# A change to a kernel

A Trainium2 kernel in raw Bass. Each change is traced through the code before it is run; then its result is given, and at the end why.

## The inputs

The reference program's inputs, by name, type and shape:

~~~text
x: float32 [8, 512, 288]
cond_1152: float32 [8, 288]
L0_cond_P: float32 [288, 64]
L0_cond_W: float32 [2016, 288]
L0_cond_b: float32 [2016]
L1_cond_w_adaln: float32 [288, 1728]
L1_cond_b_adaln: float32 [1728]
L1_cond_w_qkv: float32 [288, 864]
L1_cond_b_qkv: float32 [864]
L1_cond_w_proj: float32 [288, 288]
L1_cond_b_proj: float32 [288]
L1_cond_w_gate: float32 [288, 4]
L1_cond_w1: float32 [4, 288, 1152]
L1_cond_b1: float32 [4, 1152]
L1_cond_w2: float32 [4, 1152, 288]
L1_cond_b2: float32 [4, 288]
~~~

## The kernel

This version passes the check below. Parts that the changes do not touch are left out, as marked.

~~~python
from contextlib import ExitStack
import concourse.bass as bass
from concourse import mybir
F32 = mybir.dt.float32
F32R = mybir.dt.float32r
BF16 = mybir.dt.bfloat16
ALU = mybir.AluOpType
ACT = mybir.ActivationFunctionType
AX = mybir.AxisListType
NB, T, C = 8, 512, 288
NT = T // 128
D = 64
CH = 96
NCH = C // CH
NH = 16
HD = C // NH
HP = 7
MT = 5
MROWS = [HP * HD] * 4 + [2 * C - 4 * HP * HD]
NPAIR = 6
KROWS = NPAIR * HD
NPART = 3
SCALE = HD ** -0.5
NE = 4
HID = 1152
HT = HID // 128
STACK = 96
XW = 256 + STACK
VW = 20
NSQ = 16
NG = NE * NB
# ... lines 32 to 34 left out
UP_DONE, DIAG_DONE = range(1, 3)
def vf_step(piece):
    return 3 + piece * 2 // 3
MODS_AT = tuple(range(19, 31))
GATES_AT = (60, 62)
SQ0 = 31
TAYLOR = [1.0]
for _k in range(1, 12):
    TAYLOR.append(TAYLOR[-1] / _k)
def build(nc, x, condT, P, WT, bU, w_adaln, b_adaln, w_qkv, b_qkv, w_proj, b_proj, w_gate, w1, b1T, w2, b2, out):
    up_d = nc.dram_tensor("up_scratch", (NB, D, D), F32).ap()
    gate_d = nc.dram_tensor("gate_scratch", (NB, 2, C), F32).ap()
    rot_d = nc.dram_tensor("rot_scratch", (NB, D, C), F32).ap()
    mod_d = nc.dram_tensor("mod_scratch", (NB, 128, 12), F32).ap()
    qk_d = nc.dram_tensor("qk_scratch", (2 * NH, NPART, HD, T), BF16).ap()
    xn_d = nc.dram_tensor("xn_scratch", (NB, 128, 5, T), F32).ap()
    with ExitStack() as ctx:
        def sb(name, shape, dt=F32, c=ctx):
            return c.enter_context(nc.sbuf_tensor(name, shape, dt))
        def sem(name):
            return ctx.enter_context(nc.semaphore(name))
        R = [ctx.enter_context(nc.psum_tensor(f"ringR{k}", [128, 512], F32)) for k in range(2)]
        ST = [ctx.enter_context(nc.psum_tensor(f"ringS{k}", [128, 2, 512], F32)) for k in range(2)]
        OB = [ctx.enter_context(nc.psum_tensor(f"bankO{k}", [128, 512], F32)) for k in range(2)]
# ... lines 59 to 72 left out
        wql = sb("wql", [128, 2, 3 * C], F32R, ab)
        bqk = sb("bqk", [128, MT], F32, ab)
        bv = sb("bv", [128, C], F32, ab)
        U = sb("U", [CH, NCH, D], F32, ab)
# ... lines 77 to 79 left out
        A = sb("A", [CH, NCH, D], F32, a)
        V0 = sb("V0", [CH, D], F32, a)
        a0m = sb("a0m", [CH, 2], F32, a)
        maskge = sb("maskge", [CH, D], F32, a)
        striu = sb("striu", [D, D], F32, a)
        Es = sb("Es", [CH, D], F32, a)
        sc = sb("sc", [CH, 16], F32, a)
        t1 = sb("t1", [CH, D], F32, a)
        cc = sb("cc", [CH, D], F32, a)
        VT = sb("VT", [D, C], F32, a)
        XX = sb("XX", [D, 2, D], F32, a)
        Y = sb("Y", [D, D], F32, a)
        UT = sb("UT", [D, C], F32, a)
        dd = sb("dd", [D, 4], F32, a)
        sT = sb("sT", [CH, NCH, NB], F32, a)
        cT = sb("cT", [CH, NCH, NB], F32, a)
        eT = sb("eT", [CH, NCH, NB], F32, a)
        wad = sb("wad", [CH, NCH, 6 * C], F32, a)
        wad2 = sb("wad2", [CH, NCH, 4, STACK], F32, a)
        bad = sb("bad", [1, 6 * C], F32, a)
        bad2 = sb("bad2", [1, 4, STACK], F32, a)
        modt = sb("modt", [128, NB, 12], F32, a)
        gts = sb("gts", [NB, 2, C], F32, a)
        wts = sb("wts", [CH, 4, NCH, 512], F32, a)
        vf = sb("vf", [NB, D * D], F32, a)
        bUs = sb("bUs", [D, D], F32, a)
        Ab = sb("Ab", [D, NB, D], F32, a)
        A2 = sb("A2", [D, NB, D], F32, a)
        A3 = sb("A3", [D, NB, D], F32, a)
        A4 = sb("A4", [D, NB, D], F32, a)
        Bk = sb("Bk", [D, NB, D], F32, a)
        RR = sb("RR", [D, NB, D], F32, a)
        RT = sb("RT", [D, NB, D], F32, a)
        L = sb("L", [D, NB, D], F32, a)
        rs = sb("rs", [D, NB], F32, a)
        nrm = sb("nrm", [NB, 2], F32, a)
        pw = sb("pw", [NB, 2, NSQ], F32, a)
        fs = sb("fs", [NB, NSQ + 1], F32, a)
        fq = sb("fq", [NB, NSQ], F32, a)
        dg = sb("dg", [NB, NB, NSQ + 1], F32, a)
        fsb = sb("fsb", [D, NB, NSQ + 1], F32, a)
        Gs = sb("Gs", [D, NB, C], F32, a)
        a.close()
        Qs = sb("Qs", [128, NH, T], BF16, ab)
        Ks = sb("Ks", [128, NH, T], BF16, ab)
        PT = sb("PT", [128, 2, NT, T], F32, ab)
        Va = sb("Va", [128, NT, NH, VW], F32, ab)
        xin = sb("xin", [128, NT, C], F32, ab)
        xT = sb("xT", [CH, NCH, T], F32, ab)
        zT = sb("zT", [D, T], F32, ab)
        oTh = sb("oTh", [VW, T], F32, ab)
        st6 = sb("st6", [128, 2, NT, 6], F32, ab)
        mv = sb("mv", [128, 2, NT, 2], F32, ab)
        ve = sb("ve", [128, 2, NT], F32, ab)
        rstd = sb("rstd", [128, 2, NT], F32, ab)
        xh = sb("xh", [128, NT, XW], F32, ab)
        F = sb("F", [128, 3, T], F32, ab)
        prt = sb("prt", [128, 2, NPART, T], BF16, ab)
        Hh = sb("Hh", [128, 3, T], F32R, ab)
        Hl = sb("Hl", [128, 2, T], F32R, ab)
        Nh = sb("Nh", [128, 3, T], F32R, ab)
        Nl = sb("Nl", [128, 2, T], F32R, ab)
        QF = sb("QF", [128, 2, T], F32, ab)
        mx = sb("mx", [128, NT, NH // NT, NT], F32, ab)
        mr = sb("mr", [128, 16], F32, ab)
        mp = sb("mp", [128, NPART, 16], BF16, ab)
        mTs = sb("mTs", [48, 2, 128], BF16, ab)
        rec = sb("rec", [128, 2, NT, 2], F32, ab)
        o = sb("o", [128, NT, C], F32, ab)
        gat = sb("gat", [128, 2, C], F32, ab)
        rot = sb("rot", [D, C], F32, ab)
        modf = sb("modf", [128, 12], F32, ab)
        modn = sb("modn", [128, 12], F32, ab)
        yt = sb("yt", [128, 2, C], F32, ab)
        lg = sb("lg", [128, NT, NE], F32, ab)
        k1 = sb("k1", [128, NT, NE], F32, ab)
        k2 = sb("k2", [128, NT, NE], F32, ab)
        us = sb("us", [128, NT, NE], F32, ab)
        l2 = sb("l2", [128, NT, NE], F32, ab)
        m12 = sb("m12", [128, 4, NT], F32, ab)
        ab.close()
        et = sb("et", [128, 4, C])
        gc = sb("gc", [128, 2, C])
        wr = sb("wr", [128, HT, 3, 128], F32)
        vr = sb("vr", [128, HT, C], F32)
        w1h = sb("w1h", [128, HT, 3, 128], F32R)
        w1l = sb("w1l", [128, HT, 2, 128], F32R)
        w2h = sb("w2h", [128, HT, C], F32R)
        w2l = sb("w2l", [128, HT, C], F32R)
        b1s = sb("b1s", [128, NE * HT])
        xn = sb("xn", [128, 2, 5, T], F32R)
        GF = sb("GF", [128, 3, T])
        Gh = sb("Gh", [128, 3, T], F32R)
        Gl = sb("Gl", [128, 3, T], F32R)
        names = """const ld_P ld_cond ld_wad ld_misc ld_wq ld_bU
 e_silu s_silu p_mods mods p_gates gates mod_out gate_out p_vf vf_ready vf_out up_in expm_pool expm_ps expm_dve expm_act
 p_sq sq_ready rotm p_rot rot_ready rot_out
 qrE qrD sigma upd a0 V_ready XT_ready p_Y Y_ready p_X p_U U_ready
 wq_split dch pch
 kones vones ld_x ld_rot ld_modf ld_modn ld_gat
 xT_ps xT_sb z_ps z_sb delta_ps xrot bst mvf var_eps rstd_f xh_f1 hT_ps hF hHi hLo
 qk_ps qkF qkh qkr qkm qkl v_ps v_sb s_ps smax mparts mT_ps mT_sb st_ps expd av_ps avT tok_ps orec o_sb oT_ps oT_sb proj_ps yg x2_1
 bst2 mvn var_eps2 rstd_n xh_n nT_ps nF nHi nLo xn_out
 gl_ps lgc top g_exp cw_ready cwT_ps cwT_sb b2_ps b2g x2_2
 ld_b1 w_free w_hi w_lo m1_ps gelu ghi glo m2_ps eg acc apart""".split()
        S = {n: sem(n) for n in names}
        qin = [sem(f"qk_in_quad{k}") for k in range(4)]
        wraw = [sem(f"w_raw{t}") for t in range(HT)]
        ld_wt = [sem(f"ld_wt{k}") for k in range(4)]
        parts_out = [sem(f"parts_out{k}") for k in range(2)]
        m_in = [sem(f"max_in{k}") for k in range(2)]
        ld_xn = [sem(f"ld_xn{k}") for k in range(2)]
        ld_gc = [sem(f"ld_gc{k}") for k in range(2)]
        yout = sem("y_stored")
        block = ctx.enter_context(nc.Block())
        def fixed(i, n):
            return isinstance(i, int) and i == n
        def parts_stored(i, m):
            return (i * (3 - m % 2) + (m // 2 + 1)) * NPART * 16
        tok = OB[1][:, 0:NT * 2 * VW].rearrange("p (t s d) -> p t s d", t=NT, s=2)
        def m1_bank(t):
            return (ST[0][:, 0, :], ST[0][:, 1, :], ST[1][:, 0, :])[t % 3]
        def m2_bank(t):
            return (R[0][:], R[1][:], OB[0][:], OB[1][:])[t]
        def behind(i, h, n, first):
            return (i, h - n) if h >= n else None if first else (i - 1, h - n + NH)
        def quad_before(i, h):
            return (i, h // 4 - 1) if h else (i - 1, 3)
        XT_AT, Z_AT, DELTA_AT, NORM_AT, HT_AT, HLO_AT = 1, 3, 5, 6, 7, 10
        QK_AT = {10: (0,), 11: (1,), 12: (2,), 13: (3, 4)}
        V_AT = 9
        OT_AT, NORM2_AT = 11, 15
        PROJ_AT = {12: (0, 1), 14: (2, 3)}
        NT_AT, GATE_AT, CW_AT, B2_AT = 2, 4, 7, 8
        def wait_apart(engine, sem, value):
            engine.wait_ge(sem, value)
            engine.sem_inc(S["apart"], 1)
        def bc(ap, shape):
            return ap.to_broadcast(shape)
        @block.sync
        def _(sp):
            sp.dma_start(A[:], P.rearrange("(t p) d -> p t d", p=CH)).then_inc(S["ld_P"], 16)
            sp.dma_start(cT[:], condT.rearrange("(t p) b -> p t b", p=CH)).then_inc(S["ld_cond"], 16)
            def load_wt(n):
                sp.dma_start(wts[:, n % 4], WT[:, n * 512:(n + 1) * 512].rearrange("(t p) n -> p t n", p=CH))\
                    .then_inc(ld_wt[n % 4], 16)
            for n in range(4):
                load_wt(n)
            sp.dma_start(bUs[:], bU).then_inc(S["ld_bU"], 16)
            for n in range(4, 8):
                sp.wait_ge(S["p_vf"], n - 3)
                load_wt(n)
            sp.dma_start(wad[:], w_adaln.rearrange("(t p) n -> p t n", p=CH)).then_inc(S["ld_wad"], 16)
            sp.dma_start(bad[:], b_adaln.rearrange("(o n) -> o n", o=1)).then_inc(S["ld_wad"], 16)
            for k, s in enumerate((0, 1, 3, 4)):
                for r in range(3):
                    sp.dma_start(wad2[:, :, k, 32 * r:32 * r + 32],
                                 w_adaln[:, s * C + 256:(s + 1) * C].rearrange("(t p) n -> p t n", p=CH)).then_inc(S["ld_wad"], 16)
                    sp.dma_start(bad2[:, k, 32 * r:32 * r + 32],
                                 b_adaln[s * C + 256:(s + 1) * C].rearrange("(o n) -> o n", o=1)).then_inc(S["ld_wad"], 16)
            sp.wait_ge(S["vf_ready"], 8)
            sp.dma_start(up_d.rearrange("b i j -> b (i j)"), vf[:]).then_inc(S["vf_out"], 16)
            sp.wait_ge(S["vf_out"], 16)
            sp.dma_start(Ab[:], up_d.rearrange("b i j -> i b j")).then_inc(S["up_in"], 16)
            sp.dma_start(wqr[:, 0:2, :], w_qkv[0:256, :].rearrange("(t p) n -> p t n", p=128)).then_inc(S["ld_wq"], 16)
            sp.dma_start(wgr[:, 0:2, :], w_gate[0:256, :].rearrange("(t p) n -> p t n", p=128)).then_inc(S["ld_wq"], 16)
            for r in range(3):
                sp.dma_start(wqr[32 * r:32 * r + 32, 2, :], w_qkv[256:C, :]).then_inc(S["ld_wq"], 16)
                sp.dma_start(wgr[32 * r:32 * r + 32, 2, :], w_gate[256:C, :]).then_inc(S["ld_wq"], 16)
            sp.dma_start(wp[:], w_proj.rearrange("(t p) n -> p t n", p=CH)).then_inc(S["ld_misc"], 16)
            sp.dma_start(b2s[:], b2).then_inc(S["ld_misc"], 16)
            for m in range(MT):
                sp.dma_start(bqk[0:MROWS[m], m:m + 1],
                             b_qkv[m * HP * HD:m * HP * HD + MROWS[m]].rearrange("(p o) -> p o", o=1)).then_inc(S["ld_misc"], 16)
            sp.dma_start(bv[:], b_qkv[2 * C:3 * C].partition_broadcast(128)).then_inc(S["ld_misc"], 16)
            sp.dma_start(bp[:], b_proj.partition_broadcast(128)).then_inc(S["ld_misc"], 16)
            sp.wait_ge(S["mods"], 8)
            sp.dma_start(mod_d.rearrange("b p k -> p b k"), modt[:]).then_inc(S["mod_out"], 16)
            sp.wait_ge(S["gates"], 2)
            sp.dma_start(gate_d, gts[:]).then_inc(S["gate_out"], 16)
            sp.wait_ge(S["rot_ready"], 8)
            sp.dma_start(rot_d.rearrange("b d n -> d b n"), Gs[:]).then_inc(S["rot_out"], 16)
            sp.wait_ge(S["rot_out"], 16)
            sp.wait_ge(S["mod_out"], 16)
            sp.wait_ge(S["gate_out"], 16)
            sp.wait_ge(S["wq_split"], 5)
            def load_front(i):
                if not (isinstance(i, int) and i == 0):
                    wait_apart(sp, S["xrot"], i * NT)
                    sp.wait_ge(S["xT_ps"], i * 3)
                    sp.wait_ge(S["delta_ps"], i * NT)
                    wait_apart(sp, S["hF"], i * 3)
                sp.dma_start(xin[:], x[i].rearrange("(t p) c -> p t c", p=128)).then_inc(S["ld_x"], 16)
                sp.dma_start(rot[:], rot_d[i]).then_inc(S["ld_rot"], 16)
                sp.dma_start(modf[:], mod_d[i]).then_inc(S["ld_modf"], 16)
            def load_tail(i):
                if not (isinstance(i, int) and i == 0):
                    wait_apart(sp, S["nF"], i * 3)
                    wait_apart(sp, S["b2g"], i * NT)
                sp.dma_start(modn[:], mod_d[i]).then_inc(S["ld_modn"], 16)
                sp.dma_start(gat[:], gate_d[i].partition_broadcast(128)).then_inc(S["ld_gat"], 16)
            def store_parts(i):
                for m in range(MT):
                    wait_apart(sp, S["qkl"], i * MT + m + 1)
                    n = MROWS[m] // HD
                    for p in range(NPART):
                        sp.dma_start(qk_d[m * HP:m * HP + n, p], prt[0:MROWS[m], m % 2, p, :]).then_inc(parts_out[m % 2], 16)
            def load_quad(i, q):
                if q == 0:
                    sp.wait_ge(parts_out[0], parts_stored(i, 4))
                    wait_apart(sp, parts_out[1], parts_stored(i, 3))
                if not (isinstance(i, int) and i == 0):
                    wait_apart(sp, S["st_ps"], (i - 1) * 32 + 8 * q + 8)
                h = 4 * q
                for stack, base, groups in ((Ks, NH, ((0, 3, 0), (3, 2, 0), (5, 1, 0))), (Qs, 0, None)):
                    if groups:
                        for g, n, p in groups:
                            src = qk_d[base + h:base + h + 4, p:p + n].rearrange("h p d t -> (p d) h t")
                            sp.dma_start(stack[g * HD:(g + n) * HD, h:h + 4, :], src).then_inc(qin[q], 16)
                    else:
                        for g, p in enumerate((0, 0, 0, 1, 1, 2)):
                            src = qk_d[base + h:base + h + 4, p].rearrange("h d t -> d h t")
                            sp.dma_start(stack[g * HD:(g + 1) * HD, h:h + 4, :], src).then_inc(qin[q], 16)
            def load_max(i, q):
                wait_apart(sp, S["mT_sb"], i * 4 + q + 1)
                sp.dma_start(Qs[KROWS:KROWS + NPART, 4 * q:4 * q + 4, :], mTs[:, q % 2, :]).then_inc(m_in[q % 2], 16)
            def store_xn(i):
                sp.wait_ge(S["nHi"], i * 4 + 4)
                wait_apart(sp, S["nLo"], i * 2 + 2)
                sp.dma_start(xn_d[i, :, 0:2, :], Nh[:, 0:2, :].bitcast(F32)).then_inc(S["xn_out"], 16)
                sp.dma_start(xn_d[i, :, 2:4, :], Nl[:].bitcast(F32)).then_inc(S["xn_out"], 16)
                sp.dma_start(xn_d[i, 0:STACK, 4, :], Nh[0:STACK, 2, :].bitcast(F32)).then_inc(S["xn_out"], 16)
            load_front(0)
            store_parts(0)
            for q in range(4):
                load_quad(0, q)
            def sequence(i, first=False, second=False, last=False):
                early = not (first or second)
                if not last:
                    load_front(i + 1)
                if not first:
                    load_max(i - 1, 3)
                    load_quad(i, 2)
                load_max(i, 0)
                if early:
                    store_xn(i - 2)
                if not first:
                    load_quad(i, 3)
                    load_tail(i - 1)
                load_max(i, 1)
                load_max(i, 2)
                if not last:
                    store_parts(i + 1)
                    load_quad(i + 1, 0)
                    load_quad(i + 1, 1)
            def load_expert(e):
                for t in range(HT):
                    if not (isinstance(e, int) and e == 0):
                        wait_apart(sp, S["w_hi"], e * HT * 2)
                        wait_apart(sp, S["w_lo"], e * HT * 3)
                    cols = slice(t * 128, (t + 1) * 128)
                    sp.dma_start(wr[:, t, 0:2, :], w1[e, 0:256, cols].rearrange("(c p) n -> p c n", p=128)).then_inc(wraw[t], 16)
                    for r in range(3):
                        sp.dma_start(wr[32 * r:32 * r + 32, t, 2, :], w1[e, 256:C, cols]).then_inc(wraw[t], 16)
                    sp.dma_start(vr[:, t, :], w2[e, cols, :]).then_inc(wraw[t], 16)
            sequence(0, first=True)
            sequence(1, second=True)
            with sp.Fori(2, NB - 1) as i:
                sequence(i)
            sequence(NB - 1, last=True)
            load_max(NB - 1, 3)
            store_xn(NB - 2)
            load_tail(NB - 1)
            sp.wait_ge(S["st_ps"], NB * 32)
            sp.wait_ge(S["av_ps"], NB * 32)
            sp.wait_ge(S["v_sb"], NB * NT)
            load_expert(0)
            store_xn(NB - 1)
            sp.wait_ge(S["xn_out"], NB * 48)
            sp.wait_ge(S["x2_2"], NB * NT)
            sp.dma_start(b1s[:], b1T).then_inc(S["ld_b1"], 16)
            def group_loads(e, pair, u, peeled=False):
                b = pair * 2 + u
                if not peeled:
                    g1 = e * NB + pair * 2 + (u - 1)
                    wait_apart(sp, S["m1_ps"], g1 * HT)
                    wait_apart(sp, S["eg"], g1 * NT)
                sp.dma_start(xn[:, u, 0:4, :].bitcast(F32), xn_d[b, :, 0:4, :]).then_inc(ld_xn[u], 16)
                sp.dma_start(xn[0:STACK, u, 4, :].bitcast(F32), xn_d[b, 0:STACK, 4, :]).then_inc(ld_xn[u], 16)
                sp.dma_start(gc[:, u, :], gate_d[b, 1, :].partition_broadcast(128)).then_inc(ld_gc[u], 16)
            group_loads(0, 0, 0, peeled=True)
            group_loads(0, 0, 1, peeled=True)
            load_expert(1)
            with sp.Fori(1, NB // 2) as p:
                for u in range(2):
                    group_loads(0, p, u)
            with sp.Fori(1, NE - 1) as e:
                with sp.Fori(0, NB // 2) as p:
                    for u in range(2):
                        group_loads(e, p, u)
                load_expert(e + 1)
            with sp.Fori(0, NB // 2) as p:
                for u in range(2):
                    group_loads(NE - 1, p, u)
            with sp.Fori(0, NB) as b:
                wait_apart(sp, S["acc"], ((NE - 1) * NB) * NT + (b + 1) * NT)
                sp.dma_start(out[b].rearrange("(t p) c -> p t c", p=128), X2[:, b]).then_inc(yout, 16)
            sp.wait_ge(yout, NB * 16)
        @block.gpsimd
        def _(pool):
            chain = [0]
            def link(ins):
                chain[0] += 1
                ins.then_inc(S["pch"], 1)
                pool.wait_ge(S["pch"], chain[0])
            link(pool.memset(ident[:], 0.0))
            link(pool.affine_select(out=ident[:], in_=ident[:], compare_op=ALU.not_equal, fill=1.0, base=0,
                                    pattern=[[-1, 128]], channel_multiplier=1))
            link(pool.tensor_copy(identb[:], ident[:]))
            link(pool.memset(ones[:], 1.0))
            link(pool.memset(nhalf[:], -0.5))
            link(pool.memset(modt[:], 0.0))
            link(pool.memset(maskge[:], 1.0))
            link(pool.affine_select(out=maskge[:], in_=maskge[:], compare_op=ALU.is_ge, fill=0.0, base=0,
                                    pattern=[[-1, D]], channel_multiplier=1))
            link(pool.memset(striu[:], 1.0))
            link(pool.affine_select(out=striu[:], in_=striu[:], compare_op=ALU.is_gt, fill=0.0, base=0,
                                    pattern=[[1, D]], channel_multiplier=-1))
            for t in range(NSQ):
                pool.memset(pw[:, 0, t:t + 1], 2.0 ** t).then_inc(S["pch"], 1)
                pool.memset(pw[:, 1, t:t + 1], 2.0 ** -(t + 1)).then_inc(S["pch"], 1)
            chain[0] += 2 * NSQ
            pool.wait_ge(S["pch"], chain[0])
            pool.memset(sc[:, 15:16], 0.0).then_inc(S["const"], 1)
            pool.wait_ge(S["s_silu"], 2)
            pool.tensor_tensor(sT[:], cT[:], eT[:], ALU.mult).then_inc(S["s_silu"], 1)
            pool.wait_ge(S["up_in"], 16)
            pool.wait_ge(S["ld_bU"], 16)
            pool.tensor_tensor(Ab[:], Ab[:], bc(bUs[:].unsqueeze(1), [D, NB, D]), ALU.add).then_inc(S["expm_pool"], 1)
            pool.wait_ge(S["expm_dve"], FLAGS_DONE)
            pool.tensor_tensor(dg[:], bc(ident[0:NB, 0:NB].unsqueeze(2), [NB, NB, NSQ + 1]),
                               bc(fs[:].unsqueeze(1), [NB, NB, NSQ + 1]), ALU.mult).then_inc(S["expm_pool"], 1)
            pool.wait_ge(S["ld_wq"], 128)
            pool.tensor_copy(wqh[:, 0:2, :], wqr[:, 0:2, :]).then_inc(S["wq_split"], 1)
            pool.tensor_copy(wqh[0:STACK, 2, :], wqr[0:STACK, 2, :]).then_inc(S["wq_split"], 1)
            pool.tensor_copy(wgh[:, 0:2, :], wgr[:, 0:2, :]).then_inc(S["wq_split"], 1)
            pool.tensor_copy(wgh[0:STACK, 2, :], wgr[0:STACK, 2, :]).then_inc(S["wq_split"], 1)
            pool.wait_ge(S["wq_split"], 4)
            link(pool.tensor_tensor(wql[:], wqr[:, 0:2, :], wqh[:, 0:2, :].bitcast(F32), ALU.subtract))
            link(pool.tensor_tensor(wgl[:], wgr[:, 0:2, :], wgh[:, 0:2, :].bitcast(F32), ALU.subtract))
            link(pool.tensor_tensor(wqh[64:96, 2, :], wqr[64:96, 2, :], wqh[64:96, 2, :].bitcast(F32), ALU.subtract))
            pool.tensor_tensor(wgh[64:96, 2, :], wgr[64:96, 2, :], wgh[64:96, 2, :].bitcast(F32), ALU.subtract)\
                .then_inc(S["wq_split"], 1)
            pool.wait_ge(S["sq_ready"], 2 * NSQ)
            pool.tensor_tensor(RT[:], RT[:], bc(ident[0:D, 0:D].unsqueeze(1), [D, NB, D]), ALU.subtract).then_inc(S["rotm"], 1)
            pool.wait_ge(S["rot_out"], 16)
            pool.wait_ge(S["mod_out"], 16)
            pool.wait_ge(S["gate_out"], 16)
            pool.wait_ge(S["p_rot"], NB)
            pool.memset(Ks[96:128], 1.0).then_inc(S["kones"], 1)
            pool.wait_ge(S["kones"], 1)
            pool.memset(Va[:, :, :, HD:HD + 1], 1.0).then_inc(S["vones"], 1)
            pool.wait_ge(S["vones"], 1)
            pool.memset(Va[:, :, :, HD + 1:VW], 0.0).then_inc(S["vones"], 1)
            def eps_pow(i, k, mean_sem, out_sem, chain_sem):
                wait_apart(pool, mean_sem, i * NT + NT)
                pool.tensor_scalar(ve[:, k], mv[:, k, :, 1], 1.0, 1e-6, ALU.mult, ALU.add).then_inc(chain_sem, 1)
                wait_apart(pool, chain_sem, i + 1)
                pool.tensor_tensor(rstd[:, k], ve[:, k], nhalf[:], ALU.pow).then_inc(out_sem, 1)
            def split_front(i):
                for c in range(3):
                    rows = 128 if c < 2 else STACK
                    wait_apart(pool, S["hF"], i * 3 + c + 1)
                    if c == 0 and not fixed(i, 0):
                        wait_apart(pool, S["v_ps"], i * NT)
                    pool.tensor_copy(Hh[0:rows, c, :], F[0:rows, c, :]).then_inc(S["hHi"], 1)
                pool.wait_ge(S["hHi"], i * 4 + 3)
                pool.tensor_tensor(Hh[32:64, 2, :], F[32:64, 2, :], Hh[32:64, 2, :].bitcast(F32), ALU.subtract)\
                    .then_inc(S["hHi"], 1)
                pool.wait_ge(S["hHi"], i * 4 + 4)
            def last_parts(i, tiles=range(MT)):
                for m in tiles:
                    pool.wait_ge(S["qkm"], i * MT + m + 1)
                    pool.tensor_tensor(prt[0:MROWS[m], m % 2, 2, :], QF[0:MROWS[m], m % 2, :],
                                       prt[0:MROWS[m], m % 2, 1, :], ALU.subtract).then_inc(S["qkl"], 1)
            def split_expert(e, tiles=range(HT)):
                for t in tiles:
                    wait_apart(pool, wraw[t], e * 80 + 80)
                    if not (isinstance(e, int) and e == 0):
                        wait_apart(pool, S["m2_ps"], (e * NB - 1) * HT + (t + 1))
                    pool.tensor_copy(w1h[:, t, 0:2, :], wr[:, t, 0:2, :]).then_inc(S["w_hi"], 1)
                    pool.tensor_copy(w1h[0:STACK, t, 2, :], wr[0:STACK, t, 2, :]).then_inc(S["w_free"], 1)
                    pool.tensor_copy(w2h[:, t, :], vr[:, t, :]).then_inc(S["w_hi"], 1)
                    pool.wait_ge(S["w_hi"], e * (2 * HT) + (2 * t + 2))
                    pool.wait_ge(S["w_free"], e * HT + (t + 1))
                    pool.tensor_tensor(w1l[:, t], wr[:, t, 0:2, :], w1h[:, t, 0:2, :].bitcast(F32), ALU.subtract)\
                        .then_inc(S["w_lo"], 1)
                    pool.wait_ge(S["w_lo"], e * (3 * HT) + (3 * t + 1))
                    pool.tensor_tensor(w1h[64:96, t, 2, :], wr[64:96, t, 2, :], w1h[64:96, t, 2, :].bitcast(F32),
                                       ALU.subtract).then_inc(S["w_lo"], 1)
                    pool.wait_ge(S["w_lo"], e * (3 * HT) + (3 * t + 2))
                    pool.tensor_tensor(w2l[:, t, :], vr[:, t, :], w2h[:, t, :].bitcast(F32), ALU.subtract)\
                        .then_inc(S["w_lo"], 1)
            def split_tail(i):
                for c in range(3):
                    rows = 128 if c < 2 else STACK
                    wait_apart(pool, S["nF"], i * 3 + c + 1)
                    if c == 0 and not fixed(i, 0):
                        pool.wait_ge(S["xn_out"], i * 48)
                        wait_apart(pool, S["gl_ps"], i)
                    pool.tensor_copy(Nh[0:rows, c, :], F[0:rows, c, :]).then_inc(S["nHi"], 1)
                pool.wait_ge(S["nHi"], i * 4 + 3)
                pool.tensor_tensor(Nh[32:64, 2, :], F[32:64, 2, :], Nh[32:64, 2, :].bitcast(F32), ALU.subtract)\
                    .then_inc(S["nHi"], 1)
                pool.wait_ge(S["nHi"], i * 4 + 4)
            def sequence(i, first=False, second=False, last=False):
                for h in range(NH):
                    if h == NT_AT and not (first or second):
                        split_tail(i - 2)
                    if h == NORM_AT and not last:
                        eps_pow(i + 1, 0, S["mvf"], S["rstd_f"], S["var_eps"])
                    if h == HT_AT and not last:
                        split_front(i + 1)
                    if h in QK_AT and not last:
                        last_parts(i + 1, QK_AT[h])
                    if h == NORM2_AT and not first:
                        eps_pow(i - 1, 1, S["mvn"], S["rstd_n"], S["var_eps2"])
            eps_pow(0, 0, S["mvf"], S["rstd_f"], S["var_eps"])
            split_front(0)
            last_parts(0)
            sequence(0, first=True)
            sequence(1, second=True)
            with pool.Fori(2, NB - 1) as i:
                sequence(i)
            sequence(NB - 1, last=True)
            split_tail(NB - 2)
            split_expert(0, range(0, 3))
            eps_pow(NB - 1, 1, S["mvn"], S["rstd_n"], S["var_eps2"])
            split_tail(NB - 1)
            split_expert(0, range(3, HT))
            with pool.Fori(1, NE) as e:
                split_expert(e)
        @block.scalar
        def _(act):
            act.wait_ge(S["ld_cond"], 16)
            act.activation(eT[:], cT[:], ACT.Exp, scale=-1.0).then_inc(S["e_silu"], 1)
            def side(k):
                for n in range(8):
                    if k == vf_step(3 * n + 2):
                        act.wait_ge(S["p_vf"], n + 1)
                        act.activation(vf[:, n * 512:(n + 1) * 512], bank[2 + n % 2][0:NB, :], ACT.Copy).then_inc(S["vf_ready"], 1)
                if k == MODS_AT[-1]:
                    act.wait_ge(S["p_mods"], 1)
# ... lines 533 to 580 left out
            act.wait_ge(S["rot_out"], 16)
            act.wait_ge(S["ld_misc"], 16 * (4 + MT))
            act.wait_ge(S["wq_split"], 5)
            def xT_out(i):
                for c in range(NCH):
                    act.wait_ge(S["xT_ps"], i * 3 + c + 1)
                    act.activation(xT[:, c, :], R[c % 2][0:CH, :], ACT.Copy).then_inc(S["xT_sb"], 1)
            def z_out(i):
                act.wait_ge(S["z_ps"], i + 1)
                act.activation(zT[:], R[1][0:D, :], ACT.Copy).then_inc(S["z_sb"], 1)
            def hT_out(i, nosplit=False):
                act.wait_ge(S["ld_modf"], i * 16 + 16)
                for c in range(3):
                    rows = 128 if c < 2 else STACK
                    act.wait_ge(S["hT_ps"], i * 3 + c + 1)
                    if c == 0 and not fixed(i, 0):
                        act.wait_ge(S["hHi"], i * 4)
                        act.wait_ge(S["hLo"], i * 2)
                        if not fixed(i, 1):
                            act.wait_ge(S["nHi"], (i - 2) * 4)
                            act.wait_ge(S["nLo"], (i - 2) * 2)
                    act.activation(F[0:rows, c, :], R[c % 2][0:rows, :], ACT.Identity, scale=modf[0:rows, 3 + c:4 + c],
                                   bias=modf[0:rows, c:c + 1]).then_inc(S["hF"], 1)
            def qk_out(i, tiles=range(MT)):
                for m in tiles:
                    rows = MROWS[m]
                    act.wait_ge(S["qk_ps"], i * MT + m + 1)
                    if m >= 2:
                        act.wait_ge(S["qkl"], i * MT + (m - 1))
                        act.wait_ge(parts_out[m % 2], parts_stored(i, m - 2))
                    elif not fixed(i, 0):
                        act.wait_ge(S["qkl"], i * MT)
                        act.wait_ge(parts_out[m % 2], parts_stored(i - 1, 4 - m % 2))
                    src = R[(m + 1) % 2][0:rows, :]
# ... lines 615 to 617 left out
            def mT_out(i, q):
                act.wait_ge(S["mT_ps"], i * 4 + q + 1)
                if q >= 2 or not fixed(i, 0):
                    act.wait_ge(m_in[q % 2], (i * 2 + q // 2) * 16)
                act.activation(mTs[:, q % 2, :], R[0][0:48, 0:64].bitcast(BF16), ACT.Copy).then_inc(S["mT_sb"], 1)
            def exps(i, h, k):
                act.wait_ge(S["st_ps"], i * 32 + (2 * h + k + 1))
                if h >= 2 or not fixed(i, 0):
                    act.wait_ge(S["av_ps"], i * 32 + (2 * (h - 2) + k + 1))
                act.activation(PT[:, h % 2, 2 * k:2 * k + 2, :], ST[k][:], ACT.Exp, scale=SCALE)\
                    .then_inc(S["expd"], 1)
            def av_out(i, h):
                act.wait_ge(S["av_ps"], i * 32 + (2 * h + 2))
                if h or not fixed(i, 0):
                    act.wait_ge(S["tok_ps"], i * NH + h)
                act.activation(oTh[:], OB[0][0:VW, :], ACT.Copy).then_inc(S["avT"], 1)
            def oT_out(i):
                for c in range(NCH):
                    act.wait_ge(S["oT_ps"], i * 3 + c + 1)
                    act.activation(xT[:, c, :], R[c % 2][0:CH, :], ACT.Copy).then_inc(S["oT_sb"], 1)
# ... lines 638 to 650 left out
            def gate_exp(i):
                act.wait_ge(S["top"], i + 1)
                act.activation(m12[:, 3, :], m12[:, 2, :], ACT.Exp).then_inc(S["g_exp"], 1)
            def cwT_out(i):
                act.wait_ge(S["cwT_ps"], i + 1)
                act.activation(zT[0:NE, :], R[0][0:NE, :], ACT.Copy).then_inc(S["cwT_sb"], 1)
# ... lines 657 to 733 left out
        def _(v):
            chain = [0]
            def link(ins):
                chain[0] += 1
                ins.then_inc(S["dch"], 1)
                v.wait_ge(S["dch"], chain[0])
# ... lines 740 to 745 left out
            def poly(k, dst):
                c = TAYLOR[4 * k:4 * k + 4]
                link(v.tensor_scalar(dst[:], A3[:], c[3], None, ALU.mult))
                link(v.scalar_tensor_tensor(dst[:], A2[:], c[2], dst[:], ALU.mult, ALU.add))
                link(v.scalar_tensor_tensor(dst[:], Ab[:], c[1], dst[:], ALU.mult, ALU.add))
                return v.scalar_tensor_tensor(dst[:], I8, c[0], dst[:], ALU.mult, ALU.add)
            def view8(b):
                return b[0:D].rearrange("p (b j) -> p b j", b=NB)
# ... lines 754 to 781 left out
            def square(t):
                v.wait_ge(S["p_sq"], 2 * t + 2)
                flag = bc(fsb[:, :, t:t + 1].bitcast(mybir.dt.int32), [D, NB, D])
                for dst, src in ((RR, bank[2]), (RT, bank[3])):
                    v.copy_predicated(dst[:], flag, view8(src)).then_inc(S["sq_ready"], 1)
# ... lines 787 to 791 left out
                def signal(ins):
                    chain[0] += 1
                    ins.then_inc(S["dch"], 1)
# ... lines 795 to 843 left out
            def xrot(i):
                v.wait_ge(S["ld_x"], i * 16 + 16)
                for t in range(NT):
                    v.wait_ge(S["delta_ps"], i * NT + t + 1)
                    v.tensor_tensor(X2[:, i, t, :], R[t % 2][:, 0:C], xin[:, t, :], ALU.add).then_inc(S["xrot"], 1)
                for t in range(NT):
                    wait_apart(v, S["xrot"], i * NT + t + 1)
                    v.bn_stats(st6[:, 0, t, :], X2[:, i, t, :]).then_inc(S["bst"], 1)
                for t in range(NT):
                    wait_apart(v, S["bst"], i * NT + t + 1)
                    v.bn_aggr(mv[:, 0, t, :], st6[:, 0, t, :]).then_inc(S["mvf"], 1)
            def normalise(i, k, ready, done):
                v.wait_ge(ready, i + 1)
                for t in range(NT):
                    v.tensor_scalar(xh[:, t, 0:256], X2[:, i, t, 0:256], mv[:, k, t, 0:1], rstd[:, k, t:t + 1],
                                    ALU.subtract, ALU.mult).then_inc(done, 1)
                    last = X2[:, i, t, 256:C]
                    v.tensor_scalar(xh[:, t, 256:XW].rearrange("p (r n) -> p r n", r=3),
                                    bc(last.unsqueeze(1), [128, 3, 32]), mv[:, k, t, 0:1], rstd[:, k, t:t + 1],
                                    ALU.subtract, ALU.mult).then_inc(done, 1)
            def norm_front(i):
                if not fixed(i, 0):
                    v.wait_ge(S["hT_ps"], i * 3)
                    if not fixed(i, 1):
                        v.wait_ge(S["nT_ps"], (i - 2) * 3)
                normalise(i, 0, S["rstd_f"], S["xh_f1"])
            def h_lo(i):
                if not (isinstance(i, int) and i == 0):
                    v.wait_ge(S["v_ps"], i * NT)
                for c in range(2):
                    v.wait_ge(S["hHi"], i * 4 + c + 1)
                    v.tensor_tensor(Hl[:, c, :], F[:, c, :], Hh[:, c, :].bitcast(F32), ALU.subtract).then_inc(S["hLo"], 1)
            def qk_parts(i, tiles=range(MT)):
                for m in tiles:
                    rows, s = MROWS[m], m % 2
                    v.wait_ge(S["qkF"], i * MT + m + 1)
                    v.wait_ge(S["qkh"], i * MT + m + 1)
                    v.tensor_tensor(QF[0:rows, s, :], QF[0:rows, s, :], prt[0:rows, s, 0, :], ALU.subtract)\
                        .then_inc(S["qkr"], 1)
                    v.wait_ge(S["qkr"], i * MT + m + 1)
                    v.tensor_copy(prt[0:rows, s, 1, :], QF[0:rows, s, :]).then_inc(S["qkm"], 1)
            def v_out(i):
                v.wait_ge(S["av_ps"], i * 32)
                for t in range(NT):
                    v.wait_ge(S["v_ps"], i * NT + t + 1)
                    v.tensor_tensor(Va[:, t, :, 0:HD], R[t % 2][:, 0:C].rearrange("p (h d) -> p h d", h=NH),
                                    bv[:].rearrange("p (h d) -> p h d", h=NH), ALU.add).then_inc(S["v_sb"], 1)
            def maxima(i, h):
                q, s = h // 4, h % 4
                for t in range(NT):
                    v.wait_ge(S["s_ps"], i * 64 + (4 * h + t + 1))
                    v.tensor_reduce(mx[:, q, s, t:t + 1], R[t % 2][:], AX.X, ALU.max, negate=True).then_inc(S["smax"], 1)
# ... lines 896 to 910 left out
            def o_out(i, p):
                v.wait_ge(S["tok_ps"], i * NH + 2 * p + 2)
                src = tok
                v.reciprocal(rec[:, p % 2], src[:, :, :, HD]).then_inc(S["orec"], 1)
                v.wait_ge(S["orec"], i * 8 + p + 1)
                if p == 0:
                    v.wait_ge(S["oT_ps"], i * 3)
                v.tensor_tensor(o[:, :, 2 * p * HD:2 * (p + 1) * HD].rearrange("p t (s d) -> p t s d", s=2),
                                src[:, :, :, 0:HD], bc(rec[:, p % 2].unsqueeze(3), [128, NT, 2, HD]), ALU.mult)\
                    .then_inc(S["o_sb"], 1)
            def x2_attn(i, tiles=range(NT)):
                v.wait_ge(S["ld_gat"], i * 16 + 16)
                for pair in range(min(tiles) // 2, max(tiles) // 2 + 1):
                    two, base = (2 * pair, 2 * pair + 1), i * 8 + 4 * pair
                    for t in two:
# ... lines 926 to 933 left out
                    for t in two:
                        wait_apart(v, S["x2_1"], i * NT + t + 1)
                        v.bn_stats(st6[:, 1, t, :], X2[:, i, t, :]).then_inc(S["bst2"], 1)
                for t in range(NT) if max(tiles) == NT - 1 else ():
                    wait_apart(v, S["bst2"], i * NT + t + 1)
                    v.bn_aggr(mv[:, 1, t, :], st6[:, 1, t, :]).then_inc(S["mvn"], 1)
            def norm_tail(i):
                v.wait_ge(S["nT_ps"], i * 3)
                fronts = i + 3 if not isinstance(i, int) else min(i + 3, NB)
                v.wait_ge(S["hT_ps"], fronts * 3)
                normalise(i, 1, S["rstd_n"], S["xh_n"])
            def n_lo(i):
                for c in range(2):
                    v.wait_ge(S["nHi"], i * 4 + c + 1)
                    v.tensor_tensor(Nl[:, c, :], F[:, c, :], Nh[:, c, :].bitcast(F32), ALU.subtract).then_inc(S["nLo"], 1)
            def seq(base, per, done=0):
                n = [done]
                def step(ins):
                    n[0] += 1
                    ins.then_inc(S["lgc"], 1)
                    v.wait_ge(S["lgc"], base * per + n[0])
                return step, n
            NLG = 20
            def first_of(step, mask, eq):
                step(v.tensor_copy(mask[:, :, 0:1], eq[:, :, 0:1]))
                step(v.tensor_scalar(us[:, :, 0:1], eq[:, :, 0:1], -1.0, 1.0, ALU.mult, ALU.add))
                for e in range(1, NE):
                    step(v.tensor_tensor(mask[:, :, e:e + 1], eq[:, :, e:e + 1], us[:, :, 0:1], ALU.mult))
                    if e + 1 < NE:
                        step(v.tensor_tensor(us[:, :, 0:1], us[:, :, 0:1], mask[:, :, e:e + 1], ALU.subtract))
            def first_expert(i):
                step, n = seq(i, NLG)
                v.wait_ge(S["gl_ps"], i + 1)
                step(v.tensor_copy(lg[:], R[0][:, 0:NT * NE].rearrange("p (t e) -> p t e", t=NT)))
                step(v.tensor_reduce(m12[:, 0, :], lg[:], AX.X, ALU.max))
                step(v.tensor_tensor(l2[:], lg[:], bc(m12[:, 0, :].unsqueeze(2), [128, NT, NE]), ALU.is_equal))
                first_of(step, k1, l2)
                assert n[0] == NLG // 2
            def second_expert(i):
                step, n = seq(i, NLG, NLG // 2)
                step(v.scalar_tensor_tensor(l2[:], k1[:], -3.0e38, lg[:], ALU.mult, ALU.add))
                step(v.tensor_reduce(m12[:, 1, :], l2[:], AX.X, ALU.max))
                step(v.tensor_tensor(l2[:], l2[:], bc(m12[:, 1, :].unsqueeze(2), [128, NT, NE]), ALU.is_equal))
                first_of(step, k2, l2)
                v.tensor_tensor(m12[:, 2, :], m12[:, 1, :], m12[:, 0, :], ALU.subtract).then_inc(S["top"], 1)
                assert n[0] == NLG
# ... lines 980 to 992 left out
            def b2_add(i):
                for t in range(NT):
                    v.wait_ge(S["b2_ps"], i * NT + t + 1)
                    v.tensor_tensor(yt[:, t % 2, :], R[(t + 1) % 2][:, 0:C], gat[:, 1, :], ALU.mult).then_inc(S["b2g"], 1)
                    v.wait_ge(S["b2g"], i * NT + t + 1)
                    v.tensor_tensor(X2[:, i, t, :], X2[:, i, t, :], yt[:, t % 2, :], ALU.add).then_inc(S["x2_2"], 1)
# ... lines 999 to 1082 left out
        def _(pe):
# ... lines 1084 to 1162 left out
            def products(dst, lhsT, rhs, done):
                for b in range(NB):
                    last = mm(dst[0:D, b * D:(b + 1) * D], lhsT[:, b, :], rhs[:, b, :], start=True, stop=True)
                last.then_inc(done, 1)
# ... lines 1167 to 1208 left out
            pe.wait_ge(S["wq_split"], 5)
            pe.wait_ge(S["ld_misc"], 16 * (4 + MT))
            read = [None, None]
            def ring(k, done, value):
                if read[k % 2] is not None:
                    pe.wait_ge(*read[k % 2])
                read[k % 2] = (done, value)
                return R[k % 2]
            def transposed(i, src, width, ps, readers):
                for c in range(3):
                    rows = min(width, (XW if width == 128 else C) - c * width)
                    r = ring(c, readers, i * 3 + c + 1)
                    for t in range(NT):
                        last = pe.transpose(r[0:rows, t * 128:(t + 1) * 128], src[:, t, c * width:c * width + rows], ident[:])
                    last.then_inc(ps, 1)
            def split_mm(dst, left, right, n):
                (lh, ll), (rh, rl) = left, right
                k = 0
                for c in range(2):
                    for p, q in ((lh, rh), (ll, rh), (lh, rl)):
                        mm(dst, p(c), q(c), start=(k == 0), stop=False)
                        k += 1
                return mm(dst, lh(2), rh(2), start=False, stop=True)
            def f_xT(i):
                pe.wait_ge(S["ld_x"], i * 16 + 16)
                transposed(i, xin, CH, S["xT_ps"], S["xT_sb"])
            def f_z(i):
                pe.wait_ge(S["xT_sb"], i * 3 + 3)
                r = ring(1, S["z_sb"], i + 1)
                for c in range(NCH):
                    last = mm(r[0:D, :], U[:, c, :], xT[:, c, :], start=(c == 0), stop=(c == NCH - 1))
                last.then_inc(S["z_ps"], 1)
            def f_delta(i):
                pe.wait_ge(S["z_sb"], i + 1)
                pe.wait_ge(S["ld_rot"], i * 16 + 16)
                for t in range(NT):
                    r = ring(t, S["xrot"], i * NT + t + 1)
                    mm(r[:, 0:C], zT[:, t * 128:(t + 1) * 128], rot[:], start=True, stop=True).then_inc(S["delta_ps"], 1)
            def f_hT(i):
                pe.wait_ge(S["xh_f1"], i * 8 + 8)
                transposed(i, xh, 128, S["hT_ps"], S["hF"])
            def f_qk(i, tiles=range(MT)):
                pe.wait_ge(S["hHi"], i * 4 + 4)
                pe.wait_ge(S["hLo"], i * 2 + 2)
                for m in tiles:
                    rows = MROWS[m]
                    cols = slice(m * HP * HD, m * HP * HD + rows)
                    r = ring(m + 1, S["qkh"], i * MT + m + 1)
                    split_mm(r[0:rows, :],
                             (lambda c: wqh[0:128 if c < 2 else STACK, c, cols], lambda c: wql[:, c, cols]),
                             (lambda c: Hh[0:128 if c < 2 else STACK, c, :], lambda c: Hl[:, c, :]), 512)\
                        .then_inc(S["qk_ps"], 1)
            def m_v(i):
                for t in range(NT):
                    tok = slice(t * 128, (t + 1) * 128)
                    r = ring(t, S["v_sb"], i * NT + t + 1)
                    split_mm(r[:, 0:C],
                             (lambda c: Hh[0:128 if c < 2 else STACK, c, tok], lambda c: Hl[:, c, tok]),
                             (lambda c: wqh[0:128 if c < 2 else STACK, c, 2 * C:3 * C], lambda c: wql[:, c, 2 * C:3 * C]), C)\
                        .then_inc(S["v_ps"], 1)
            def m_scores(i, h, t):
                r = ring(t, S["smax"], i * 64 + (4 * h + t + 1))
                mm(r[:], Qs[0:KROWS, h, t * 128:(t + 1) * 128], Ks[0:KROWS, h, :], start=True, stop=True)\
                    .then_inc(S["s_ps"], 1)
            def m_shifted(i, h, k):
                if h % 4 == 0 and k == 0:
                    pe.wait_ge(m_in[h // 4 % 2], (i * 2 + (h // 8 + 1)) * 16)
                if h or not fixed(i, 0):
                    pe.wait_ge(S["expd"], i * 32 + (2 * h - 1 + k))
                for n in range(2):
                    kt = 2 * k + n
                    last = mm(ST[k][:, n, :], Ks[0:KROWS + NPART, h, kt * 128:(kt + 1) * 128], Qs[0:KROWS + NPART, h, :],
                              start=True, stop=True)
                last.then_inc(S["st_ps"], 1)
            def m_av(i, h, k):
                if h == 0 and k == 0:
                    pe.wait_ge(S["v_sb"], i * NT + NT)
                if k == 0 and (h or not fixed(i, 0)):
                    pe.wait_ge(S["avT"], i * NH + h)
                pe.wait_ge(S["expd"], i * 32 + (2 * h + k + 1))
                for kt in (2 * k, 2 * k + 1):
                    last = mm(OB[0][0:VW, :], Va[:, kt, h, :], PT[:, h % 2, kt, :], start=(kt == 0), stop=(kt == NT - 1))
                last.then_inc(S["av_ps"], 1)
            def m_tok(i, h):
                p = h // 2
                if h % 2 == 0 and (p or not fixed(i, 0)):
                    pe.wait_ge(S["o_sb"], i * 8 + p)
                wait_apart(pe, S["avT"], i * NH + (h + 1))
                for t in range(NT):
                    last = pe.transpose(tok[:, t, h % 2, :], oTh[:, t * 128:(t + 1) * 128], ident[0:VW, 0:VW])
                last.then_inc(S["tok_ps"], 1)
            def m_mT(i, q):
                pe.wait_ge(S["mparts"], i * 16 + 4 * q + 4)
                r = ring(0, S["mT_sb"], i * 4 + q + 1)
                pe.sem_inc(S["apart"], 1)
                pe.transpose(r[0:48, 0:64].bitcast(BF16), mp[:].rearrange("p k n -> p (k n)"), identb[:])\
                    .then_inc(S["mT_ps"], 1)
            def t_oT(i):
                pe.wait_ge(S["o_sb"], i * 8 + 8)
                transposed(i, o, CH, S["oT_ps"], S["oT_sb"])
            def t_proj(i, tiles=range(NT)):
                pe.wait_ge(S["oT_sb"], i * 3 + 3)
                for t in tiles:
                    r = ring(t, S["yg"], i * 8 + (4 * (t // 2) + t % 2 + 1))
                    for c in range(NCH):
                        last = mm(r[:, 0:C], xT[:, c, t * 128:(t + 1) * 128], wp[:, c, :], start=(c == 0), stop=(c == NCH - 1))
                    last.then_inc(S["proj_ps"], 1)
            def t_nT(i):
                pe.wait_ge(S["xh_n"], i * 8 + 8)
                transposed(i, xh, 128, S["nT_ps"], S["nF"])
            def t_gate(i):
                pe.wait_ge(S["nHi"], i * 4 + 4)
                pe.wait_ge(S["nLo"], i * 2 + 2)
                r = ring(0, S["lgc"], i * 20 + 1)
                for t in range(NT):
                    tok = slice(t * 128, (t + 1) * 128)
                    last = split_mm(r[:, t * NE:(t + 1) * NE],
                                    (lambda c: Nh[0:128 if c < 2 else STACK, c, tok], lambda c: Nl[:, c, tok]),
                                    (lambda c: wgh[0:128 if c < 2 else STACK, c, :], lambda c: wgl[:, c, :]), NE)
                last.then_inc(S["gl_ps"], 1)
            def t_cwT(i):
                pe.wait_ge(S["cw_ready"], i * 6 + 6)
                r = ring(0, S["cwT_sb"], i + 1)
                for t in range(NT):
                    last = pe.transpose(r[0:NE, t * 128:(t + 1) * 128], lg[:, t, :], ident[:])
                last.then_inc(S["cwT_ps"], 1)
            def t_b2(i):
                pe.wait_ge(S["cwT_sb"], i + 1)
                for t in range(NT):
                    r = ring(t + 1, S["b2g"], i * NT + t + 1)
                    mm(r[:, 0:C], zT[0:NE, t * 128:(t + 1) * 128], b2s[:], start=True, stop=True).then_inc(S["b2_ps"], 1)
            def sequence(i, first=False, second=False, last=False):
                for h in range(NH):
                    st, av, tk = (behind(i, h, n, first) for n in (8, 10, 11))
                    if h % 4 == 0:
                        pe.wait_ge(qin[h // 4], (i + 1) * 144)
                    if av:
                        m_av(*av, 0)
# ... lines 1347 to 1428 left out
                def hidden(t):
                    pe.wait_ge(S["w_lo"], e * (3 * HT) + 3 * (t + 1))
                    if later or t >= 3:
                        pe.wait_ge(S["gelu"], g * HT + (t - 2))
                    split_mm(m1_bank(t),
                             (lambda c: w1h[0:128 if c < 2 else STACK, t, c, :], lambda c: w1l[:, t, c, :]),
                             (lambda c: xn[:, u, c, :] if c < 2 else xn[0:STACK, u, 4, :], lambda c: xn[:, u, 2 + c, :]), 512)\
                        .then_inc(S["m1_ps"], 1)
                def combine(t):
                    pe.wait_ge(S["glo"], g * HT + (t + 1))
                    if t == 0 and later:
                        pe.wait_ge(S["eg"], g * NT)
                    for m in range(NT):
                        tok = slice(m * 128, (m + 1) * 128)
                        dst = m2_bank(m)[:, 0:C]
                        mm(dst, Gh[:, t % 3, tok], w2h[:, t, :], start=(t == 0), stop=False)
                        mm(dst, Gh[:, t % 3, tok], w2l[:, t, :], start=False, stop=False)
                        last = mm(dst, Gl[:, t % 3, tok], w2h[:, t, :], start=False, stop=(t == HT - 1))
                    last.then_inc(S["m2_ps"], 1)
# ... lines 1448 to 1461 left out
def kernel(**inputs):
# ... lines 1463 to 1466 left out
    W = get("L0_cond_W")
    iu, ju = _np.triu_indices(D, k=1)
    WT = _np.zeros((C, D * D), W.dtype)
# ... lines 1470 to 1480 left out
    args = [nc.dram_tensor(f"in_{k}", a.shape, F32, kind="ExternalInput").ap() for k, a in arrays.items()]
    y = nc.dram_tensor("out_y", (NB, T, C), F32, kind="ExternalOutput").ap()
# ... lines 1483 to 1486 left out
~~~

## The check

Each version is built for the chip and then run in the instruction-level simulator with its race detector on. The run must end, and the outputs must be finite and agree with the reference within bounds. A version can fail by a data race, a semaphore race, a deadlock, NaN or inf, wrong values, a read of memory that it has not written, or a refusal by the build. The simulator fills memory that was never written with NaN and refuses most reads of bytes that still belong to an earlier tile.

## Change 1, to the kernel above

~~~diff
--- before.py
+++ after.py
@@ -278,8 +278,11 @@
                     wait_apart(sp, S["b2g"], i * NT)
                 sp.dma_start(modn[:], mod_d[i]).then_inc(S["ld_modn"], 16)
                 sp.dma_start(gat[:], gate_d[i].partition_broadcast(128)).then_inc(S["ld_gat"], 16)
-            def store_parts(i):
-                for m in range(MT):
+            def store_parts(i, tiles=range(MT)):
+                if 0 in tiles and not fixed(i, 0):
+                    for q in range(4):
+                        wait_apart(sp, qin[q], i * 144)
+                for m in tiles:
                     wait_apart(sp, S["qkl"], i * MT + m + 1)
                     n = MROWS[m] // HD
                     for p in range(NPART):
@@ -327,9 +330,11 @@
                     load_quad(i, 3)
                     load_tail(i - 1)
                 load_max(i, 1)
+                if not last:
+                    store_parts(i + 1, (0, 1))
                 load_max(i, 2)
                 if not last:
-                    store_parts(i + 1)
+                    store_parts(i + 1, (2, 3, 4))
                     load_quad(i + 1, 0)
                     load_quad(i + 1, 1)
             def load_expert(e):
~~~

### Trace

1. Hunk 1: `store_parts` gains `tiles`. When tile 0 is included and the batch is not fixed 0, it waits for `qin[q] >= i * 144` on all four quads and bumps `apart`. The loop now runs over `tiles`. Hunk 2: in `sequence`, tiles 0 and 1 of batch i+1 are stored before `load_max(i, 2)`, and tiles 2, 3, 4 after it. Touched: `qk_d`, `prt`, `parts_out`, `qin`, `mTs`, and SP's issue order.

2. Can the new count be met? One `load_quad` issues three K groups and six Q groups, nine DMAs of 16, so 144. In `sequence(0)` the call is `store_parts(1, (0, 1))` and waits for 144; quads 0 to 3 of batch 0 were issued before `sequence(0)`. At i=4 the wait is 720: quads 0 and 1 of batch 4 came from `sequence(3)`, and quads 2 and 3 are issued earlier in `sequence(4)`. At i=6 it is 1008. At i=7 `last` skips the stores. `store_parts(0)` skips the waits through `fixed(0, 0)`, and the (2, 3, 4) call contains no 0. Every awaited DMA is already issued.

3. Could a different increment meet these waits? Batch i+1's quad loads are issued by the same queue after the wait, so the total cannot exceed (i+1)*144 there. The value needs every increment of all nine DMAs. The Trainium skill's DMA page says only the full count means all data landed, and this is the full count. `apart` has no printed waiter.

4. Are earlier overwrites of `qk_d` safe? Tile 0 holds heads 0 to 6, tile 1 heads 7 to 13, tile 2 heads 14 to 20. Quad 3's Q load of batch i reads heads 12 to 15, hence tiles 1 and 2. Queue order alone would not protect that read. The new `wait_apart(sp, qin[q], i * 144)` covers all four quads before the first store, and tiles 2 to 4 follow the same wait. That closes the write-after-read.

5. Do the stores read finished `prt` bytes? Each still waits for `qkl >= (i+1)*5 + m + 1`. Pool raises it after `qkm`, which Vector raises after waiting on `qkh` and `qkF`. The visible reuse guards, `qkl` and `parts_out[m % 2]` in `qk_out`, are unchanged. Store order 0, 1, 2, 3, 4 is unchanged too: `parts_out[0]` gains 3*48 and `parts_out[1]` 2*48 per batch, matching `parts_stored`.

6. Does the moved wait make a cycle? SP now needs `qkl` for m=0 and m=1 of batch i+1 before issuing `load_max(i, 2)`. `QK_AT` places those tiles at slots 10 and 11. `m_shifted` runs eight heads behind, so head 8, which needs `load_max(i, 2)` through `m_in[0] >= (i*2+2)*16`, belongs to slot 0 of the next sequence. Head 4, at slot 12, needs `load_max(i, 1)`, which still precedes the new stores.

7. Does ACT need the delayed load earlier? `mT_out(i, 2)` waits for `m_in[0] >= (2i+1)*16`, supplied by `load_max(i, 0)`. `mT_out(i, 3)` waits for `m_in[1] >= (2i+1)*16`, supplied by `load_max(i, 1)`. Only `mT_out(i+1, 0)` needs `load_max(i, 2)`. The same guards keep `mTs` intact while that load is late.

8. Does tile 0 or 1 itself wait on something behind SP? `qk_out(i+1, 0)` and `(i+1, 1)` need batch i's last part stores, issued in the previous sequence. `qk_out` m=2 needs the m=0 store, m=3 the m=1 store; both now leave sooner. m=4 needs the m=2 store, which remains behind `load_max(i, 2)` as before. Pool's `last_parts` follows `split_front` at slot 7, whose inputs do not need that max load. Quad 3's load needs `st_ps >= i*32`, head 15 of batch i-1 at slot 7. No cycle appears for first, middle or last trips, though parts of the ACT, Vector and PE `sequence` bodies are left out.

9. Next loads: `load_quad(i+1, 0)` still waits for both final `parts_out` totals before reading `qk_d`, so splitting the call loses no write-to-read order. `load_max(i, 2)` still follows `load_quad(i, 2)`, whose `st_ps` wait retired the old readers of those `Qs` columns.

10. Builder side: `fixed` is defined before use, tuples support `in`, and dynamic `(i+1)*144` has the form PE's `qin` wait uses. No operand or allocation is new.

11. The riskiest access is tile 1's store over heads 12 and 13 while quad 3 may be reading them; the four full-count `qin` waits close it. The second risk, a slot cycle, is closed by the eight-head lag on the printed lines. The forecast is a pass, with some doubt left for the unseen sequences.

Verdict before the run: it passes the check (chance of passing: 88 in 100).

### Result

The version passed the check.

## Why change 1 passed

A near version failed with a data race:

~~~text
RaceCondition: Single-core race (core 0)
WRITE(qk_scratch) without proper synchronization with prior op READ(qk_scratch) that updates qk_in_quad3 to 240, but this WRITE only waited on qk_in_quad3 >= 144. Both are SDMA packets (numbered per (queue, engine) ring, over the whole run, in the order their producers registered them): prior is packets on HWDGE queue of SP (qSPDynamicHW) engines 0,1,2,3,4,5,6,7,8 (#171 on engine 0); current is packets on HWDGE queue of SP (qSPDynamicHW) engines 0,1,2,3,4,5,6 (#181 on engine 0): the two DMAs spray these bytes over their engines differently (or the simulator does not know which engine moves whi [cut]
[cut]
~~~

From that version to this one:

~~~diff
--- before.py
+++ after.py
@@ -280,4 +280,7 @@
                 sp.dma_start(gat[:], gate_d[i].partition_broadcast(128)).then_inc(S["ld_gat"], 16)
             def store_parts(i, tiles=range(MT)):
+                if 0 in tiles and not fixed(i, 0):
+                    for q in range(4):
+                        wait_apart(sp, qin[q], i * 144)
                 for m in tiles:
                     wait_apart(sp, S["qkl"], i * MT + m + 1)
~~~

The exposed access is tile 1's store of batch i+1. It overwrites heads 7 to 13 of `qk_d`, while `load_quad(i, 3)` reads Q heads 12 to 15. The new `wait_apart(sp, qin[q], i * 144)` needs all nine loads of each quad, 9 * 16 = 144 per batch, so those reads have ended before any store is issued.

The near version lacks only this wait. Its message has a READ that takes `qk_in_quad3` to 240 = 144 + 96, the sixth load of batch 1's quad 3: a Q group with p = 0. The WRITE had waited only for 144, batch 0's total. It is likely tile 1's store for batch 2. Tile 1 becomes ready around slot 11, while the tensor queue waits for `qin[3]` only at slot 12, so `qkl` need not carry that wait.

In the original kernel every store of batch i+1 followed `load_max(i, 2)`. Its `mT_sb` wait likely carried the slot-12 wait, but the placement of `m_mT` is left out.

The rule, as the Trainium skill's DMA page words it, is that DMAs issued on one queue are not thereby ordered, and only the full semaphore count shows completion; the message agrees for these two DMAs, which spray their bytes over their engines differently.

On a chip. No chip run of this version is shown, and a pass in the simulator leaves that open.

The trace in hindsight. The forecast was right. Step 4 decided it: it found that quad 3 reads from tiles 1 and 2, said that queue order alone would not protect the read, and named the `qin` wait. Recounted: 5 * 144 = 720 and 7 * 144 = 1008 in step 2, and `i*32` for the quad 3 load in step 8. Steps 6 and 8 rested partly on left-out sequence bodies; the pass settles in the simulator that no cycle forms there.

To carry over. When a store to a reused DRAM scratch is moved ahead of another wait on its queue, find which wait showed that the old loads had completed, and check that the stores still follow a full-count wait on every load of the overlapping rows.
